# A change to a kernel

A Trainium2 kernel in raw Bass. Each change is traced through the code before it is run; then its result is given, and at the end why.

## The inputs

From the reference program:

~~~python
kernel_name = 'mk_macaron_d1_jaxref_r8_36e828'
_drawn_inputs = setup_inputs
def setup_inputs(seed: int=0):
    np.random.seed(seed)
    _w = jnp.asarray
    def _L0_attn_setup():
        import jax, jax.numpy as jnp
        import numpy as np
        B, N, F, H = (4, 256, 128, 16)
        DH = F // H
        SQRT_D = float(DH) ** 0.5
        key = jax.random.key(seed)
        k1, k2, k3 = jax.random.split(key, 3)
        x = jax.random.normal(k1, (B, N, F), dtype=jnp.float32)
        W_qkv = jax.random.normal(k2, (F, F), dtype=jnp.float32) * (1.0 / np.sqrt(F))
        W_o = jax.random.normal(k3, (F, F), dtype=jnp.float32) * (1.0 / np.sqrt(F))
        return {'x': x, 'W_qkv': W_qkv, 'W_o': W_o}
    _L0_attn_in = _L0_attn_setup()
    def _L0_ffn_setup():
        import jax, jax.numpy as jnp
        import numpy as np
        D, H, E, K = (128, 512, 8, 2)
        B, T = (2, 256)
        def _layernorm(x, g, b, eps=1e-05):
            mu = jnp.mean(x, axis=-1, keepdims=True)
            var = jnp.mean(jnp.square(x - mu), axis=-1, keepdims=True)
            return (x - mu) * jax.lax.rsqrt(var + eps) * g + b
        def _expert(x, g, b, W1, b1, W2, b2, Wo, bo):
            x = _layernorm(x, g, b)
            x1 = x @ W1 + b1
            x2 = jnp.clip(x @ W2 + b2, -20.0, 20.0)
            hidden = jnp.clip(x1 * (x2 * jax.nn.sigmoid(x2)), -10000.0, 10000.0)
            return jnp.clip(hidden @ Wo + bo, -10000.0, 10000.0)
        key = jax.random.key(seed)
        ks = jax.random.split(key, 6)
        s = 0.02
        return {'x': jax.random.normal(ks[0], (B, T, D), jnp.float32), 'ln_g': jnp.ones((D,), jnp.float32), 'ln_b': jnp.zeros((D,), jnp.float32), 'router_w': jax.random.normal(ks[1], (D, E), jnp.float32) * s, 'eg': jnp.ones((E, D), jnp.float32), 'eb': jnp.zeros((E, D), jnp.float32), 'W1': jax.random.normal(ks[2], (E, D, H), jnp.float32) * s, 'b1': jnp.zeros((E, H), jnp.float32), 'W2': jax.random.normal(ks[3], (E, D, H), jnp.float32) * s, 'b2': jnp.zeros((E, H), jnp.float32), 'Wo': jax.random.normal(ks[4], (E, H, D), jnp.float32) * s, 'bo': jnp.zeros((E, D), jnp.float32)}
    _L0_ffn_in = _L0_ffn_setup()
    _d = {'L0_attn_x': _L0_attn_in['x'], 'L0_attn_W_qkv': _L0_attn_in['W_qkv'], 'L0_attn_W_o': _L0_attn_in['W_o'], 'L0_ffn_ln_g': _L0_ffn_in['ln_g'], 'L0_ffn_ln_b': _L0_ffn_in['ln_b'], 'L0_ffn_router_w': _L0_ffn_in['router_w'], 'L0_ffn_eg': _L0_ffn_in['eg'], 'L0_ffn_eb': _L0_ffn_in['eb'], 'L0_ffn_W1': _L0_ffn_in['W1'], 'L0_ffn_b1': _L0_ffn_in['b1'], 'L0_ffn_W2': _L0_ffn_in['W2'], 'L0_ffn_b2': _L0_ffn_in['b2'], 'L0_ffn_Wo': _L0_ffn_in['Wo'], 'L0_ffn_bo': _L0_ffn_in['bo']}
    _x0 = _d['L0_attn_x']
    _d['L0_attn_x'] = jax.random.normal(jax.random.fold_in(jax.random.key(seed), 1), (4, 1024, 128), dtype=_x0.dtype)
    del _x0
    return _d
def setup_inputs(seed=0):
    import zlib
    import numpy as np
    out = dict(_drawn_inputs(seed))
    spreads = {'L0_ffn_ln_g': (1.0, 0.6),
     'L0_ffn_ln_b': (0.0, 0.441),
     'L0_ffn_eg': (1.0, 0.6),
     'L0_ffn_eb': (0.0, 0.8),
     'L0_ffn_b1': (0.0, 0.8),
     'L0_ffn_b2': (0.0, 0.8),
     'L0_ffn_bo': (0.0, 0.1)}
    factors = {'L0_ffn_W1': 6.827, 'L0_ffn_W2': 6.864, 'L0_ffn_Wo': 6.298}
    for name, (base, spread) in spreads.items():
        noise = np.random.default_rng([zlib.crc32(name.encode()), seed]).standard_normal(out[name].shape)
        drawn = base * np.exp(spread * noise) if base else spread * noise
        out[name] = jnp.asarray(drawn.astype(out[name].dtype))
    for name, factor in factors.items():
        out[name] = (out[name] * factor).astype(out[name].dtype)
    return out
~~~

## The kernel

This version passes the check below. Parts that the changes do not touch are left out, as marked.

~~~python
import concourse.bass as bass
from concourse import mybir
from contextlib import ExitStack
F32 = mybir.dt.float32
BF16 = mybir.dt.bfloat16
I32 = mybir.dt.int32
ALU = mybir.AluOpType
ACT = mybir.ActivationFunctionType
AX = mybir.AxisListType
class Tally:
    def __init__(self, sem):
        self.sem, self.value = sem, 0
# ... lines 13 to 19 left out
        self.place, self.emptied, self.last = {}, {}, None
        self.counts = {"act": 0, "dve": 0}
        self.before = {}
    def plan(self, name, emptier):
        assert name not in self.place, name
        self.place[name] = len(self.place) + 1
        self.before[name] = self.last
        self.counts[emptier] += 1
        self.last = self.emptied[name] = (self.by[emptier], self.counts[emptier])
# ... lines 29 to 32 left out
def build_macaron(nc, x, w_qkv, w_o, ln_g, ln_b, router_w, eg, eb, w1, b1, w2, b2, wo, bo, out):
    P = 128
    B, N, F = x.shape
    E, D, H = w1.shape
    HEADS = 16
    DH = F // HEADS
    SCALE = 1.0 / float(DH) ** 0.5
    EPS = 1e-5
    TOPK = 2
    HC = H // P
    BT = N // P
    T = B * BT
    TOKENS = B * N
    X2_LIMIT, LIMIT = 20.0, 10000.0
# ... lines 47 to 59 stand in the diff
    KROWS = MROWS + PARTS
    TEAM = 4
    TEAMS = HEADS // TEAM
    NTEAM = B * TEAMS
    HALF = N // 2
    HT = HALF // P
    OPERANDS = 3
    VS = P // TEAM
    VW = VS // 2
    PROBS = 2 * TEAM
    UNITS = 2 * BT
    UNIT = TEAM
    TURN = UNITS * UNIT
    NSCORES = NTEAM * TURN
    V, G, S, TE, Q = nc.vector, nc.gpsimd, nc.scalar, nc.tensor, nc.sync
    stack = ExitStack()
    with stack:
        def sbuf(name, shape, dt=F32, owner=stack):
            return owner.enter_context(nc.sbuf_tensor(name, shape, dt))
        def semaphore(name):
            return stack.enter_context(nc.semaphore(name))
        x_sb = sbuf("x_sb", [P, T, F])
        record = sbuf("record", [P, E, RECORD])
        ln_g_bc = sbuf("ln_g_bc", [P, F])
        ln_b_bc = sbuf("ln_b_bc", [P, F])
        router_sb = sbuf("router_sb", [P, E])
        identity = sbuf("identity", [P, P])
        before = sbuf("before", [P, P], BF16)
# ... lines 88 to 94 stand in the diff
        tiles_i = sbuf("tiles_i", [1, E], I32)
# ... lines 96 to 107 left out
        class RouteSet:
            def __init__(self, k, owner):
# ... lines 110 to 132 left out
                self.by_dve = semaphore(f"route_dve{k}")
                self.by_pool = semaphore(f"route_pool{k}")
                self.by_act = semaphore(f"route_act{k}")
                self.rows_out = [semaphore(f"rows_out{k}_{j}") for j in range(TOPK)]
        sets = [RouteSet(0, stack)]
        bank = [stack.enter_context(nc.psum_tensor(f"bank{i}", [P, 512], F32)) for i in range(4)]
# ... lines 139 to 150 stand in the diff
        filler = sbuf("filler", [P, BH, ROW], owner=first)
        first.close()
        mixing = ExitStack()
        rec = sbuf("ffn_rec", [P, SLOTS, RECORD], owner=mixing)
        block_rows = sbuf("ffn_block_rows", [P, SLOTS, BH, ROW], owner=mixing)
        block_t = sbuf("ffn_block_t", [P, 2, BLOCK], owner=mixing)
# ... lines 157 to 165 stand in the diff
        rest = xh[:, :, :].rearrange("p t f -> p (t f)")
        xh_t = attn_t = sbuf("att_xh_t", [P, N], owner=minding)
        parts = sbuf("att_parts", [P, PARTS, N], BF16, minding)
        left = sbuf("att_left", [P, OPERANDS, TEAM, N], BF16, minding)
        right = sbuf("att_right", [P, OPERANDS, TEAM, N], BF16, minding)
        values = sbuf("att_values", [P, 2, BT, HEADS, VW], owner=minding)
        neg_max = sbuf("att_neg_max", [P, 2, 2, TEAM, HT], owner=minding)
        max_rest = sbuf("att_max_rest", [TEAM * BT, P], owner=minding)
        max_parts = sbuf("att_max_parts", [TEAM * BT, 2, PARTS, P], BF16, minding)
        probs = sbuf("att_probs", [P, PROBS, HALF], owner=minding)
# ... lines 176 to 185 stand in the diff
        x_in = [semaphore(f"x_in{b}") for b in range(B)]
# ... lines 187 to 193 stand in the diff
        dve_made = semaphore("dve_made")
# ... lines 195 to 197 left out
        fold_act = semaphore("fold_act")
# ... lines 199 to 205 stand in the diff
        combined = semaphore("chunk_combined")
        hidden_ready = semaphore("hidden_ready")
# ... lines 208 to 216 stand in the diff
        blank_dve = semaphore("blank_by_dve")
# ... lines 218 to 229 left out
        exp_done = semaphore("exp_done")
        valued = semaphore("value_products")
        value_copied = semaphore("value_copied")
        out_written = semaphore("out_written")
        route_bank = [SideBank(bank[b], semaphore(f"route_full{b}"), semaphore(f"route_emptied{b}"), None)
                      for b in range(B)]
# ... lines 236 to 241 stand in the diff
        out_rows = out.rearrange("b n f -> (b n) f")
        JOBS = [(0, b, 0, BT, 0) for b in range(B)]
        JOBS += [(1, b, 0, BT, 1 + b) for b in range(B - 1)]
        JOBS += [(1, B - 1, h * HT, HT, B + h) for h in range(2)]
# ... lines 246 to 255 left out
        def by_dve(job, step):
# ... lines 257 to 299 left out
        def plan(slot, *chore):
            chores[slot].append(chore)
# ... lines 302 to 309 left out
        for i in range(NTEAM):
            b, team = divmod(i, TEAMS)
            for half in range(2):
                at = i * TURN + (half + 1) * BT * UNIT + 1
# ... lines 314 to 322 stand in the diff
                for k in range(ROUTE_STEPS):
                    plan(i * TURN + 98 + (0, 4, 7, 29, 31, 33, 37, 41, 59, 62, 66, 70, 80)[k], "route", JOBS[B + b - 1], k)
        for h in range(2):
            at = NTEAM * TURN + 18 if h else (NTEAM - 1) * TURN + BT * UNIT + 1 + 16
# ... lines 327 to 359 left out
        def sync_program():
            Q.dma_start(batch(0), batch_rows(x_rows, 0)).then_inc(x_in[0], 16)
            Q.dma_start(ln_g_bc[:, :], ln_g.unsqueeze(0).to_broadcast([P, F])).then_inc(norm_in, 16)
            Q.dma_start(ln_b_bc[:, :], ln_b.unsqueeze(0).to_broadcast([P, F])).then_inc(norm_in, 16)
            Q.dma_start(router_sb[:, :], router_w).then_inc(norm_in, 16)
            for b in range(1, B):
                Q.dma_start(batch(b), batch_rows(x_rows, b)).then_inc(x_in[b], 16)
            Q.dma_start(vec_rows[0:E, :], eg).then_inc(const_in, 16)
# ... lines 368 to 398 stand in the diff
                if job[0] == k:
                    for lane in set_of(job).rows_out:
                        Q.wait_ge(lane, scattered(job) + 16 * job[3])
            for e in range(E):
                at = Q.value_load(end_i[0:1, e:e + 1], min_val=0, max_val=E * REGION)
                Q.dma_start(rows_dram[k][bass.ds(at, BLOCK), :], filler_dram[:, :]).then_inc(filler_out[k], 16)
# ... lines 405 to 408 left out
            else:
# ... lines 410 to 415 stand in the diff
                if i == 0:
                    Q.wait_ge(filler_out[k], 16 * (E + 1))
                sync_load_rows(k, i)
                if i:
# ... lines 420 to 427 stand in the diff
            expert = Q.value_load(whose_i[0:1, 0, i:i + 1], min_val=0, max_val=E - 1)
            Q.dma_start(rec[:, i % SLOTS, :].unsqueeze(1),
                        record[:, bass.ds(expert, 1), :]).then_inc(block_in[i % SLOTS], 16)
        def sync_load_rows(k, i):
            row = Q.value_load(whose_i[0:1, 1, i:i + 1], min_val=0, max_val=E * REGION)
# ... lines 433 to 444 stand in the diff
                if i + 2 < NTEAM:
                    sync_operands(i + 2)
                for slot in range(i * TURN, (i + 1) * TURN):
# ... lines 448 to 452 left out
        def sync_chore(what, which, step):
            if what == "place" and step == 3:
# ... lines 455 to 464 stand in the diff
                Q.dma_start(q_dram[b, heads], parts[heads, :, :]).then_inc(q_out[h], 16)
# ... lines 466 to 471 left out
        def sync_operands(i):
# ... lines 473 to 478 left out
            else:
                Q.wait_ge(scored, (i - OPERANDS + 1) * TURN)
# ... lines 481 to 505 left out
        def pool_program():
            G.memset(identity[:, :], 0.0).then_inc(pool_made, 1)
            G.wait_ge(pool_made, 1)
            G.affine_select(out=identity[:, :], in_=identity[:, :], compare_op=ALU.not_equal, fill=1.0, base=0,
                            pattern=[[-1, P]], channel_multiplier=1).then_inc(pool_made, 1)
# ... lines 511 to 513 left out
            G.affine_select(out=before[:, :], in_=before[:, :], compare_op=ALU.is_gt, fill=0.0,
                            base=0, pattern=[[1, P]], channel_multiplier=-1)
# ... lines 516 to 527 stand in the diff
            pool_experts(0)
# ... lines 529 to 533 left out
            pool_experts(1)
# ... lines 535 to 540 stand in the diff
            k_ffn, b, t0, nt, _ = job
            r = set_of(job)
            src = x_sb[:, b * BT + t0:b * BT + t0 + nt, :]
            if step in (1, 6):
                G.wait_ge(*by_dve(job, SHIFTED1 if step == 1 else SHIFTED2))
                G.tensor_tensor(r.rstd[:, 0:nt], r.shifted[:, 0:nt], minus_half[:, 0:1].to_broadcast([P, nt]),
                                ALU.pow).then_inc(r.by_pool, 1)
            elif step == 2 and on_pool(job):
# ... lines 549 to 556 left out
                G.tensor_tensor(xf, xf, ln_b_bc[:, :].unsqueeze(1).to_broadcast([P, nt, F]),
                                ALU.add).then_inc(xf_by_pool, 1)
# ... lines 559 to 566 left out
            elif step == 12:
                G.wait_ge(*by_dve(job, PLACED))
                for t in range(nt):
                    for k in range(TOPK):
                        G.indirect_dma_start(rows_dram[k_ffn][:, :],
# ... lines 572 to 588 stand in the diff
            if step == 1:
                G.wait_ge(prep_dve, b + 1)
                G.tensor_tensor(r.rstd[:, 0:BT], r.shifted[:, 0:BT], minus_half[:, 0:1].to_broadcast([P, BT]),
# ... lines 592 to 598 left out
            elif step == 11 and b:
                for h in range(2):
                    G.wait_ge(*att_bank.emptied["prepare", b, 7 + 2 * h])
# ... lines 602 to 631 left out
        def scalar_route(job, step):
# ... lines 633 to 643 left out
            elif step == 10:
                S.wait_ge(*by_dve(job, LED))
# ... lines 646 to 649 left out
        def scalar_turn(k, i):
            n = k * BLOCKS + i
            S.wait_ge(turned, n + 1)
            if i >= 2:
                S.wait_ge(chunked, HC * (n - 1))
            S.copy(block_t[:, n % 2, :], turn_bank[n % 2]).then_inc(turn_copied, 1)
        def scalar_experts(k):
            if k:
                S.wait_ge(*att_bank.emptied["rows", (B - 1, 1), 2])
            else:
                S.wait_ge(fold_dve, 4)
                S.wait_ge(fold_act, 1 + E)
                for job in JOBS[:B]:
                    for lane in set_of(job).rows_out:
# ... lines 664 to 693 stand in the diff
            scalar_blank(0)
# ... lines 695 to 700 left out
            for slot in range(NSCORES):
# ... lines 702 to 705 left out
                S.activation(probs[:, slot % PROBS, :], bank[slot % 2][:, :], ACT.Exp,
                             scale=SCALE).then_inc(exp_done, 1)
# ... lines 708 to 753 left out
        def settle(instruction):
            instruction.then_inc(dve_own.sem, 1)
# ... lines 756 to 765 stand in the diff
                    vector_route(job, step)
            vector_fold()
            vector_lay_out(0)
            vector_experts(0)
# ... lines 770 to 775 stand in the diff
            bias = [record[:, :, at:at + HC] for at in (BIAS1, BIAS2)]
            for k in range(2):
# ... lines 778 to 783 stand in the diff
                            ALU.mult, ALU.add).then_inc(fold_dve, 1)
        def vector_statistics(src, nt, r):
# ... lines 786 to 791 left out
        def vector_route(job, step):
            k_ffn, b, t0, nt, _ = job
            r, side = set_of(job), side_of(job)
            src = x_sb[:, b * BT + t0:b * BT + t0 + nt, :]
            few = slice(0, nt)
            shape = [P, nt, E, E]
            theirs = r.logits[:, few, :].unsqueeze(2).to_broadcast(shape)
            mine = r.logits[:, few, :].unsqueeze(3).to_broadcast(shape)
            if step == 0:
                if k_ffn == 0:
                    V.wait_ge(x_in[b], 16)
# ... lines 803 to 863 left out
            elif step == 11:
# ... lines 865 to 885 left out
                settle(V.reciprocal(r.top[:, 1, few], r.top[:, 0, few]))
                if on_pool(job):
                    V.wait_ge(rows_by_pool, pool_jobs(job))
# ... lines 889 to 897 stand in the diff
            settle(V.tensor_tensor(end_f[:, :], total, region[0:1, :], ALU.add))
            V.tensor_copy(end_i[:, :], end_f[:, :]).then_inc(laid_out, 1)
            settle(V.tensor_scalar(tiles_f[:, :], total, float(BLOCK - 1), None, ALU.add))
# ... lines 901 to 917 left out
            V.tensor_tensor(whose[:, 1, :], whose[:, 1, :], local[:, :], ALU.add)
            settle(V.tensor_scalar(whose[:, 0, :], whose[:, 0, :], float(E - 1), None, ALU.min))
            V.tensor_copy(whose_i[:, :, :], whose[:, :, :]).then_inc(laid_out, 1)
# ... lines 921 to 926 stand in the diff
                V.wait_ge(fold_dve, 4)
                V.wait_ge(filler_made, 16)
                for job in JOBS[:B]:
# ... lines 930 to 980 stand in the diff
                vector_chore(*chore)
# ... lines 982 to 1010 left out
        def vector_chore(what, which, step):
# ... lines 1012 to 1015 left out
            elif what == "finish" and step == 2:
# ... lines 1017 to 1020 left out
                if team == 0 and b:
                    V.wait_ge(*att_bank.full(("rows", (b - 1, half), 0)))
# ... lines 1023 to 1027 left out
            elif what == "rows" and step == 3:
                b, half = which
                rows = batch(b)[:, half * HT:(half + 1) * HT, :]
                V.wait_ge(*att_bank.full(("rows", which, 2)))
                V.tensor_tensor(rows, rows, att_bank.psum[:, :].rearrange("p (t f) -> p t f", f=F),
                                ALU.add).then_inc(att_bank.by["dve"], 1)
            elif what == "prepare":
                vector_prepare(which, step)
        def vector_prepare(b, step):
# ... lines 1037 to 1043 stand in the diff
            elif step == 2 and b == 0:
                V.wait_ge(prep_pool, 1)
# ... lines 1046 to 1049 left out
            elif step == 11 and b == 0:
                for h in range(2):
                    V.wait_ge(*att_bank.emptied["prepare", b, 7 + 2 * h])
# ... lines 1053 to 1129 left out
        def tensor_turn(k, i):
            n = k * BLOCKS + i
            TE.wait_ge(block_in[i % SLOTS], 32 * block_loads(n))
            if i >= 2:
                TE.wait_ge(turn_copied, n - 1)
            for r in range(BH):
                last = TE.transpose(turn_bank[n % 2][:, r * P:(r + 1) * P], block_rows[:, i % SLOTS, r, 0:F],
                                    identity[:, :])
            last.then_inc(turned, 1)
        def tensor_experts(k):
            if k == 0:
                TE.wait_ge(fold_dve, 2)
                for job in JOBS[:B]:
                    TE.wait_ge(*route_bank[job[1]].emptied[job, "tally"])
            else:
                TE.wait_ge(att_bank.by["dve"], att_bank.counts["dve"])
                TE.wait_ge(reduced, MAX_STEPS // 2)
                TE.wait_ge(exp_done, NSCORES)
# ... lines 1148 to 1182 stand in the diff
            TE.transpose(wide[0][:, P:2 * P], o_t[:, 0, P:2 * P], identity[:, :]).then_inc(w_att_turned, 1)
# ... lines 1184 to 1332 left out
~~~

## The check

Each version is built for the chip and then run in the instruction-level simulator with its race detector on. The run must end, and the outputs must be finite and agree with the reference within bounds. A version can fail by a data race, a semaphore race, a deadlock, NaN or inf, wrong values, a read of memory that it has not written, or a refusal by the build. The simulator fills memory that was never written with NaN and refuses most reads of bytes that still belong to an earlier tile. The race detector takes semaphore waits and drains, with what follows from them, as order. Queue order serves between TensorE's matmuls and transposes, except in the row-tile case below; on another engine it does not order a compute instruction's write after an earlier compute instruction's read, whatever the distance. It also counts as data races, when nothing orders them, two engines on one PSUM bank and 32-partition quadrant, reads included; two matmuls from different row tiles of one tiling mode into one bank and quadrant; and two Pool instructions in which different Q7 cores both read or both write the same 16 partitions, the cores being counted from each operand's start partition. A wait on an engine's compute instruction covers its earlier compute instructions. Most reads of SBUF or PSUM bytes last written under another tensor's name are refused, padding included.

## Change 1, to the kernel above

~~~diff
--- before.py
+++ after.py
@@ -47,13 +47,15 @@
     W1, W2, WO = 0, H, 2 * H
     BIAS1, BIAS2, CLIP_LO, CLIP_HI = (3 * H + k * HC for k in range(4))
     BO = 3 * H + 4 * HC
-    RECORD = BO + F
-    GATE, NUMBER, ROW = F, F + 1, F + 2
+    RECORD = BO + 1
+    GATE, GOES, ROW = F, F + 1, F + 2
     BLOCK = 2 * P
     BH = BLOCK // P
     REGION = TOKENS + BLOCK
     BLOCKS = (TOPK * TOKENS - E) // BLOCK + E
     SLOTS = 6
+    YSETS = 3
+    RESULTS = TOPK * TOKENS
     PARTS = 3
     ROWS = DH * PARTS * PARTS
     MROWS = -(-ROWS // 32) * 32
@@ -88,7 +90,7 @@
         ones = sbuf("ones", [P, P], BF16)
         earlier = sbuf("earlier", [P, E, E])
         minus_half = sbuf("minus_half", [P, 1])
-        number = sbuf("number", [P, T])
+        goes = sbuf("goes", [P, T, TOPK], I32)
         region = sbuf("region", [P, E])
         block_f = sbuf("block_f", [1, BLOCKS])
         unit = sbuf("unit", [1, E])
@@ -139,12 +141,12 @@
         wide = [stack.enter_context(nc.psum_tensor(f"wide{i}", [P, 1024], F32)) for i in range(2)]
         first = ExitStack()
         sets.extend(RouteSet(k, first) for k in range(1, B))
-        VEC = 2 * E + 2 * E * HC
+        VEC = 2 * E + 2 * E * HC + E
         vec_rows = sbuf("vec_rows", [VEC, P], owner=first)
         vecs = sbuf("vecs", [P, VEC], owner=first)
         eg_col, eb_col = vecs[:, 0:E], vecs[:, E:2 * E]
-        b_col = [vecs[:, 2 * E:2 * E + E * HC], vecs[:, 2 * E + E * HC:VEC]]
-        numbering = sbuf("numbering", [P, T], I32, first)
+        b_col = [vecs[:, 2 * E + k * E * HC:2 * E + (k + 1) * E * HC] for k in range(2)]
+        bo_col = vecs[:, VEC - E:VEC]
         regions = sbuf("regions", [P, E], I32, first)
         blocks_i = sbuf("blocks_i", [1, BLOCKS], I32, first)
         spares_i = sbuf("spares_i", [P, BH], I32, first)
@@ -157,9 +159,13 @@
         x2c = sbuf("ffn_x2c", [P, 2, BLOCK], owner=mixing)
         silu = sbuf("ffn_silu", [P, 2, BLOCK], owner=mixing)
         hidden = sbuf("ffn_hidden", [P, 2, HC, BLOCK], owner=mixing)
-        y = sbuf("ffn_y", [P, 2, BH, F], owner=mixing)
-        number_i = sbuf("ffn_number_i", [P, 2, BH], I32, mixing)
+        y_t = sbuf("ffn_y_t", [P, 2, BLOCK], owner=mixing)
+        y = sbuf("ffn_y", [P, YSETS, BH, F], owner=mixing)
         mixing.close()
+        ending = ExitStack()
+        CHUNKS, CT = 2 * B, T // (2 * B)
+        last_y = sbuf("last_y", [P, CHUNKS, CT, TOPK, F], owner=ending)
+        ending.close()
         minding = ExitStack()
         xh = sbuf("att_xh", [P, BT, F], owner=minding)
         q_t = sbuf("att_q_t", [P, N], owner=minding)
@@ -176,10 +182,11 @@
         o_t = sbuf("att_o_t", [P, 2, HALF], owner=minding)
         inv_sum = sbuf("att_inv_sum", [P, HT, TEAM], owner=minding)
         attn = sbuf("att_attn", [P, BT, F], owner=minding)
+        mixed = [sbuf("att_mixed", [P, BT, F], owner=minding), xh]
         minding.close()
         rows_dram = [nc.dram_tensor(f"rows{k}_dram", [E * REGION + BLOCK, ROW], F32) for k in range(2)]
         filler_dram = nc.dram_tensor("filler_dram", [BLOCK, ROW], F32)
-        sum_dram = [nc.dram_tensor(f"sum{k}_dram", [TOKENS + BLOCK, F], F32) for k in range(2)]
+        y_dram = [nc.dram_tensor(f"y{k}_dram", [RESULTS + BLOCK, F], F32) for k in range(2)]
         q_dram = nc.dram_tensor("q_parts_dram", [B, P, PARTS, N], BF16)
         q_copies_dram = nc.dram_tensor("q_copies_dram", [B, PARTS, P, PARTS, N], BF16)
         max_dram = nc.dram_tensor("max_parts_dram", [NTEAM, 2, PARTS, TEAM, HALF], BF16)
@@ -187,7 +194,6 @@
         norm_in = semaphore("norm_and_router_in")
         const_in = semaphore("const_in")
         expert_in = [semaphore(f"expert_in{e}") for e in range(E)]
-        x_in_sum = [semaphore(f"x_into_sum{k}") for k in range(2)]
         filler_made = semaphore("filler_made")
         filler_out = [semaphore(f"filler_out{k}") for k in range(2)]
         pool_made = semaphore("pool_made")
@@ -199,7 +205,7 @@
         fold_dve = semaphore("fold_dve")
         laid_out = semaphore("laid_out")
         block_in = [semaphore(f"block_in{s}") for s in range(SLOTS)]
-        added_at = [semaphore(f"added{r}") for r in range(BH)]
+        scattered_y = [semaphore(f"y_scattered{r}") for r in range(YSETS)]
         chunked = semaphore("chunk_products")
         clipped = semaphore("chunk_clipped")
         silu_done = semaphore("silu_done")
@@ -208,9 +214,14 @@
         turned = semaphore("block_turned")
         turn_copied = semaphore("block_turn_copied")
         product = semaphore("second_product")
-        summed = semaphore("y_from_psum")
+        biased = semaphore("y_biased")
         y_clipped = semaphore("y_clipped")
+        turned_back = semaphore("y_turned_back")
         weighed = semaphore("y_weighed")
+        last_in = [semaphore(f"last_y_in{k}") for k in range(8)]
+        last_added = semaphore("last_added")
+        mixed_in = semaphore("mixed_in")
+        mixed_added = semaphore("mixed_added")
         w_att_in = semaphore("attention_weights_in")
         w_att_turned = semaphore("attention_weights_turned")
         w_att_copied = semaphore("attention_weights_copied")
@@ -236,6 +247,11 @@
         att_bank = SideBank(bank[2], semaphore("side_full"), semaphore("side_by_act"), semaphore("side_by_dve"))
         def batch_rows(tensor, b):
             return tensor[b * N:(b + 1) * N, :].rearrange("(p t) f -> p t f", p=P)
+        def results(k, b):
+            rows = y_dram[k][b * TOPK * N:(b + 1) * TOPK * N, :]
+            return rows.rearrange("(p t k) f -> p t k f", p=P, k=TOPK)
+        def y_scatters(n, r):
+            return 16 * BH * len(range(r, n, YSETS))
         def batch(b):
             return x_sb[:, b * BT:(b + 1) * BT, :]
         x_rows = x.rearrange("b n f -> (b n) f")
@@ -314,9 +330,10 @@
                 for k, wait in enumerate((1, 5, 7)):
                     plan(at + wait, "finish", (i, half), k)
                 if team == TEAMS - 1:
-                    for k, wait in enumerate((9, 10, 13, 15, 17)[:5 if half else 4]):
+                    for k, wait in enumerate((9, 10, 13, 15)):
                         plan(at + wait, "rows", (b, half), k)
             if team == 0 and b + 1 < B:
+                plan(i * TURN + 2, "mix", b + 1, 0)
                 for k, wait in enumerate((21, 23, 26, 46, 48, 50, 52, 54, 56, 58, 60, 62, 88, 90, 92, 94, 96)):
                     plan(i * TURN + wait, "prepare", b + 1, k)
             if team == 0 and b:
@@ -368,31 +385,36 @@
             Q.dma_start(vec_rows[E:2 * E, :], eb).then_inc(const_in, 16)
             Q.dma_start(vec_rows[2 * E:2 * E + E * HC, :],
                         b1.rearrange("e (c p) -> (e c) p", p=P)).then_inc(const_in, 16)
-            Q.dma_start(vec_rows[2 * E + E * HC:VEC, :],
+            Q.dma_start(vec_rows[2 * E + E * HC:2 * E + 2 * E * HC, :],
                         b2.rearrange("e (c p) -> (e c) p", p=P)).then_inc(const_in, 16)
-            Q.dma_start(record[:, :, BO:BO + F], bo.unsqueeze(0).to_broadcast([P, E, F])).then_inc(const_in, 16)
+            Q.dma_start(vec_rows[VEC - E:VEC, :], bo).then_inc(const_in, 16)
             for e in range(E):
                 Q.dma_start(record[:, e, W1:W1 + H], w1[e]).then_inc(expert_in[e], 16)
                 Q.dma_start(record[:, e, W2:W2 + H], w2[e]).then_inc(expert_in[e], 16)
                 Q.dma_start(record[:, e, WO:WO + H].rearrange("p (c d) -> p c d", d=F),
                             wo[e].rearrange("(c p) d -> p c d", p=P)).then_inc(expert_in[e], 16)
-            Q.dma_start(sum_dram[0][0:TOKENS, :], x_rows).then_inc(x_in_sum[0], 16)
-            Q.wait_ge(dve_made, 1)
+            Q.wait_ge(pool_made, 4)
             Q.dma_start(filler_dram[:, :].rearrange("(p r) c -> p r c", r=BH), filler[:, :, :]).then_inc(filler_made, 16)
             Q.wait_ge(filler_made, 16)
             for k in range(2):
                 Q.dma_start(rows_dram[k][E * REGION:E * REGION + BLOCK, :], filler_dram[:, :]).then_inc(filler_out[k], 16)
             sync_experts(0)
-            for r in range(BH):
-                Q.wait_ge(added_at[r], 16 * BLOCKS)
-            for b in range(B):
-                Q.dma_start(batch(b), batch_rows(sum_dram[0], b)).then_inc(x_in[b], 16)
+            sync_results_written(0)
             sync_attention()
             sync_experts(1)
-            for r in range(BH):
-                Q.wait_ge(added_at[r], 32 * BLOCKS)
-            Q.dma_start(out_rows, sum_dram[1][0:TOKENS, :]).then_inc(out_written, 16)
-            Q.wait_ge(out_written, 16)
+            sync_results_written(1)
+            for n in range(CHUNKS):
+                b, h = divmod(n, 2)
+                Q.dma_start(last_y[:, n, :, :, :], results(1, b)[:, h * CT:(h + 1) * CT, :, :]).then_inc(last_in[n], 16)
+            for n in range(CHUNKS):
+                b, h = divmod(n, 2)
+                Q.wait_ge(last_added, 2 * n + 2)
+                Q.dma_start(batch_rows(out_rows, b)[:, h * CT:(h + 1) * CT, :],
+                            batch(b)[:, h * CT:(h + 1) * CT, :]).then_inc(out_written, 16)
+            Q.wait_ge(out_written, 16 * CHUNKS)
+        def sync_results_written(k):
+            for r in range(YSETS):
+                Q.wait_ge(scattered_y[r], y_scatters((k + 1) * BLOCKS, r))
         def sync_experts(k):
             Q.wait_ge(laid_out, 2 * k + 1)
             for job in JOBS:
@@ -410,6 +432,7 @@
                 Q.wait_ge(valued, NTEAM * UNITS)
                 Q.wait_ge(*att_bank.emptied["rows", (B - 1, 1), 2])
                 Q.wait_ge(value_copied, 2 * NTEAM)
+                Q.wait_ge(mixed_added, 2 * B)
             for i in range(SLOTS):
                 if i == 0:
                     sync_load_record(k, i)
@@ -420,8 +443,7 @@
                     sync_load_record(k, i)
             for i in range(BLOCKS - SLOTS):
                 n = k * BLOCKS + i
-                Q.wait_ge(weighed, n + 1)
-                Q.wait_ge(product, n + 1)
+                Q.wait_ge(scattered_y[n % YSETS], y_scatters(n + 1, n % YSETS))
                 sync_load_rows(k, i + SLOTS)
                 sync_load_record(k, i + SLOTS)
         def sync_load_record(k, i):
@@ -433,12 +455,12 @@
             Q.dma_start(block_rows[:, i % SLOTS, :, :], rows_dram[k][bass.ds(row, BLOCK), :]
                         .rearrange("(p r) c -> p r c", r=BH)).then_inc(block_in[i % SLOTS], 16)
         def sync_attention():
-            Q.wait_ge(combined, HC * BLOCKS)
-            Q.wait_ge(summed, BLOCKS)
+            sync_mixed(0)
             Q.dma_start(o_t[:, 0, 0:P], w_qkv).then_inc(w_att_in, 16)
             Q.dma_start(o_t[:, 0, P:2 * P], w_o).then_inc(w_att_in, 16)
             sync_prepare(0, 12)
             sync_operands(1)
+            sync_mixed(1)
             for chore in first_chores:
                 sync_chore(*chore)
             for i in range(NTEAM):
@@ -455,10 +477,13 @@
                 sync_place(which)
             elif what == "prepare" and step == 12:
                 sync_prepare(which, step)
-            elif what == "rows" and step == 4:
-                b = which[0]
-                Q.wait_ge(*att_bank.emptied["rows", which, 2])
-                Q.dma_start(batch_rows(sum_dram[1], b), batch(b)).then_inc(x_in_sum[1], 16)
+                if which + 1 < B:
+                    sync_mixed(which + 1)
+        def sync_mixed(b):
+            if b:
+                Q.wait_ge(mixed_added, 2 * b)
+            for k in range(TOPK):
+                Q.dma_start(mixed[k][:, :, :], results(0, b)[:, :, k, :]).then_inc(mixed_in, 16)
         def sync_prepare(b, step):
             Q.wait_ge(split_done, b + 1)
             for h, heads in enumerate((slice(0, TEAM * DH), slice(TEAM * DH, P))):
@@ -516,12 +541,14 @@
             pool_settle(G.memset(earlier[:, :, :], 1.0))
             G.affine_select(out=earlier[:, :, :], in_=earlier[:, :, :], compare_op=ALU.is_gt,
                             fill=0.0, base=0, pattern=[[1, E], [-1, E]], channel_multiplier=0)
-            G.iota(numbering[:, :], pattern=[[N, B], [1, BT]], base=0, channel_multiplier=BT)
+            G.iota(goes[:, :, :], pattern=[[TOPK * N, B], [1, BT * TOPK]], base=0, channel_multiplier=BT * TOPK)
             G.iota(regions[:, :], pattern=[[REGION, E]], base=0, channel_multiplier=0)
             G.iota(blocks_i[:, :], pattern=[[1, BLOCKS]], base=0, channel_multiplier=0)
-            G.iota(spares_i[:, :], pattern=[[1, BH]], base=TOKENS, channel_multiplier=BH)
+            G.iota(spares_i[:, :], pattern=[[1, BH]], base=RESULTS, channel_multiplier=BH)
             G.memset(unit[:, :], 1.0)
             G.memset(filler[:, :, :], 0.0).then_inc(pool_made, 1)
+            G.wait_ge(pool_made, 3)
+            G.tensor_copy(filler[:, :, GOES].bitcast(I32), spares_i[:, :]).then_inc(pool_made, 1)
             for job, step in skewed():
                 if job:
                     pool_route(job, step)
@@ -535,6 +562,11 @@
         def pool_chore(what, which, step):
             if what == "prepare":
                 pool_prepare(which, step)
+            elif what == "mix":
+                G.wait_ge(mixed_in, 16 * TOPK * (which + 1))
+                for k in range(TOPK):
+                    G.wait_ge(mixed_added, 2 * which + k)
+                    G.tensor_tensor(batch(which), batch(which), mixed[k][:, :, :], ALU.add).then_inc(mixed_added, 1)
             elif what == "route":
                 pool_route(which, step)
         def pool_route(job, step):
@@ -572,17 +604,14 @@
                                              bass.IndirectOffsetOnAxis(ap=r.place_i[:, k, t:t + 1], axis=0),
                                              r.rows[:, t, k, :], None).then_inc(r.rows_out[k], 16)
         def pool_experts(k):
-            G.wait_ge(x_in_sum[k], 16 if k == 0 else 16 * B)
             for i in range(BLOCKS):
                 n = k * BLOCKS + i
                 G.wait_ge(weighed, n + 1)
-                if n:
-                    G.wait_ge(added_at[0], 16 * n)
-                    G.wait_ge(added_at[1], 16 * n)
                 for r in range(BH):
-                    G.indirect_dma_start(sum_dram[k][:, :],
-                                         bass.IndirectOffsetOnAxis(ap=number_i[:, n % 2, r:r + 1], axis=0),
-                                         y[:, n % 2, r, :], None, compute_op=ALU.add).then_inc(added_at[r], 16)
+                    G.indirect_dma_start(y_dram[k][:, :],
+                                         bass.IndirectOffsetOnAxis(
+                                             ap=block_rows[:, i % SLOTS, r, GOES:GOES + 1].bitcast(I32), axis=0),
+                                         y[:, n % YSETS, r, :], None).then_inc(scattered_y[n % YSETS], 16)
         def pool_prepare(b, step):
             r = sets[0]
             src = batch(b)
@@ -664,30 +693,47 @@
                         S.wait_ge(lane, 16 * BT)
             scalar_turn(k, 0)
             for i in range(BLOCKS):
-                m = k * BLOCKS + i
-                for c in range(HC):
-                    n = m * HC + c
-                    S.wait_ge(clipped, n + 1)
-                    if n >= 2:
-                        S.wait_ge(combined, n - 1)
-                    S.activation(silu[:, n % 2, :], x2c[:, n % 2, :], ACT.Silu,
-                                 bias=rec[:, i % SLOTS, BIAS2 + c:BIAS2 + c + 1]).then_inc(silu_done, 1)
-                    if c == 0 and i + 1 < BLOCKS:
-                        scalar_turn(k, i + 1)
-                    if c == HC - 1 and i:
-                        scalar_weigh(k, i - 1)
+                scalar_silu(k, i, 0)
+                if i + 1 < BLOCKS:
+                    scalar_turn(k, i + 1)
+                if i >= 2:
+                    scalar_weigh(k, i - 2)
+                scalar_silu(k, i, 1)
+                scalar_silu(k, i, 2)
+                if i:
+                    scalar_bias(k, i - 1)
+                scalar_silu(k, i, 3)
+            scalar_weigh(k, BLOCKS - 2)
+            scalar_bias(k, BLOCKS - 1)
             scalar_weigh(k, BLOCKS - 1)
+        def scalar_silu(k, i, c):
+            n = (k * BLOCKS + i) * HC + c
+            S.wait_ge(clipped, n + 1)
+            if n >= 2:
+                S.wait_ge(combined, n - 1)
+            S.activation(silu[:, n % 2, :], x2c[:, n % 2, :], ACT.Silu,
+                         bias=rec[:, i % SLOTS, BIAS2 + c:BIAS2 + c + 1]).then_inc(silu_done, 1)
+        def scalar_bias(k, i):
+            n, s = k * BLOCKS + i, i % SLOTS
+            S.wait_ge(product, n + 1)
+            if n >= 2:
+                S.wait_ge(turned_back, n - 1)
+            S.activation(y_t[:, n % 2, :], y_bank[n % 2], ACT.Identity,
+                         bias=rec[:, s, BO:BO + 1]).then_inc(biased, 1)
         def scalar_weigh(k, i):
             n, s = k * BLOCKS + i, i % SLOTS
-            S.wait_ge(y_clipped, n + 1)
-            S.activation(y[:, n % 2, 0, :], y[:, n % 2, 0, :], ACT.Copy, scale=block_rows[:, s, 0, GATE:GATE + 1])
-            S.activation(y[:, n % 2, 1, :], y[:, n % 2, 1, :], ACT.Copy,
-                         scale=block_rows[:, s, 1, GATE:GATE + 1]).then_inc(weighed, 1)
+            S.wait_ge(turned_back, n + 1)
+            if n >= YSETS:
+                S.wait_ge(scattered_y[n % YSETS], y_scatters(n, n % YSETS))
+            for r in range(BH):
+                last = S.activation(y[:, n % YSETS, r, :], back_bank[n % 2][:, r * P:(r + 1) * P], ACT.Copy,
+                                    scale=block_rows[:, s, r, GATE:GATE + 1])
+            last.then_inc(weighed, 1)
         def scalar_attention():
             S.wait_ge(combined, HC * BLOCKS)
             S.wait_ge(product, BLOCKS)
-            for r in range(BH):
-                S.wait_ge(added_at[r], 16 * BLOCKS)
+            for r in range(YSETS):
+                S.wait_ge(scattered_y[r], y_scatters(BLOCKS, r))
             S.wait_ge(w_att_turned, 1)
             S.copy(wqkv_t[:, :], wide[0][:, 0:P])
             S.copy(wo_t[:, :], wide[0][:, P:2 * P]).then_inc(w_att_copied, 1)
@@ -756,10 +802,8 @@
             V.wait_ge(dve_own.sem, dve_own.up())
         def vector_program():
             V.wait_ge(pool_made, 3)
-            V.tensor_copy(number[:, :], numbering[:, :])
             V.tensor_copy(region[:, :], regions[:, :])
-            V.tensor_copy(block_f[:, :], blocks_i[:, :])
-            V.tensor_copy(filler[:, :, NUMBER], spares_i[:, :]).then_inc(dve_made, 1)
+            V.tensor_copy(block_f[:, :], blocks_i[:, :]).then_inc(dve_made, 1)
             V.wait_ge(dve_made, 1)
             for job, step in skewed():
                 if job:
@@ -770,6 +814,7 @@
             vector_attention()
             vector_lay_out(1)
             vector_experts(1)
+            vector_last_sums()
         def vector_fold():
             V.wait_ge(fold_act, 1)
             V.wait_ge(fold_pe, 1 + E)
@@ -778,6 +823,7 @@
                 V.tensor_tensor(bias[k], wide[1][:, k * 512:k * 512 + E * HC].rearrange("p (e c) -> p e c", c=HC),
                                 b_col[k].rearrange("p (e c) -> p e c", c=HC), ALU.add).then_inc(fold_dve, 1)
             V.wait_ge(fold_dve, 2)
+            V.tensor_copy(record[:, :, BO], bo_col)
             V.tensor_scalar(record[:, :, CLIP_LO:CLIP_LO + HC], bias[1], -1.0, -X2_LIMIT,
                             ALU.mult, ALU.add).then_inc(fold_dve, 1)
             V.tensor_scalar(record[:, :, CLIP_HI:CLIP_HI + HC], bias[1], -1.0, X2_LIMIT,
@@ -889,9 +935,8 @@
                 V.tensor_scalar(r.rows[:, few, 0, GATE], r.top[:, 1, few], 0.5, None, ALU.mult)
                 V.scalar_tensor_tensor(r.rows[:, few, 1, GATE], r.top[:, 1, few], 0.5, r.ratio[:, few],
                                        ALU.mult, ALU.mult)
-                V.tensor_copy(r.rows[:, few, :, NUMBER],
-                              number[:, b * BT + t0:b * BT + t0 + nt].unsqueeze(2).to_broadcast([P, nt, TOPK])
-                              ).then_inc(r.by_dve, 1)
+                V.tensor_copy(r.rows[:, few, :, GOES].bitcast(I32),
+                              goes[:, b * BT + t0:b * BT + t0 + nt, :]).then_inc(r.by_dve, 1)
         def vector_lay_out(k):
             ended = [j for j in JOBS if j[0] == k][-1]
             total = set_of(ended).counts[0:1, ended[3], :]
@@ -921,6 +966,7 @@
         chunk_bank = [bank[0], bank[1], bank[2], wide[0][:, 0:512]]
         y_bank = [bank[3][:, 0:BLOCK], wide[1][:, 0:BLOCK]]
         turn_bank = [wide[0][:, 512:512 + BLOCK], wide[1][:, 512:512 + BLOCK]]
+        back_bank = [bank[3][:, BLOCK:2 * BLOCK], wide[1][:, BLOCK:2 * BLOCK]]
         def vector_experts(k):
             if k == 0:
                 V.wait_ge(fold_act, 1 + E)
@@ -930,51 +976,61 @@
                     for lane in set_of(job).rows_out:
                         V.wait_ge(lane, 16 * BT)
             for i in range(BLOCKS):
-                m = k * BLOCKS + i
-                s = i % SLOTS
-                for c in range(HC):
-                    n = m * HC + c
-                    V.wait_ge(chunked, n + 1)
-                    if n >= 2:
-                        V.wait_ge(silu_done, n - 1)
-                    V.tensor_scalar(x2c[:, n % 2, :], chunk_bank[n % 4][:, 0:BLOCK],
-                                    rec[:, s, CLIP_LO + c:CLIP_LO + c + 1], rec[:, s, CLIP_HI + c:CLIP_HI + c + 1],
-                                    ALU.max, ALU.min).then_inc(clipped, 1)
-                    if (i, c) != (0, 0):
-                        vector_combine(n - 1, (i if c else i - 1) % SLOTS)
-                    if c == HC - 1 and i:
-                        vector_add_block(k, i - 1)
-            vector_combine((k + 1) * BLOCKS * HC - 1, (BLOCKS - 1) % SLOTS)
-            vector_add_block(k, BLOCKS - 1)
-        def vector_combine(n, s):
-            m, c = divmod(n, HC)
+                vector_clip(k, i, 0)
+                if i:
+                    vector_combine(k, i - 1, 3)
+                    vector_clip_hidden(k, i - 1)
+                vector_clip(k, i, 1)
+                vector_combine(k, i, 0)
+                vector_clip(k, i, 2)
+                vector_combine(k, i, 1)
+                vector_combine(k, i, 2)
+                if i:
+                    vector_clip_y(k, i - 1)
+                vector_clip(k, i, 3)
+            vector_combine(k, BLOCKS - 1, 3)
+            vector_clip_hidden(k, BLOCKS - 1)
+            vector_clip_y(k, BLOCKS - 1)
+        def vector_clip(k, i, c):
+            n, s = (k * BLOCKS + i) * HC + c, i % SLOTS
+            V.wait_ge(chunked, n + 1)
+            if n >= 2:
+                V.wait_ge(silu_done, n - 1)
+            V.tensor_scalar(x2c[:, n % 2, :], chunk_bank[n % 4][:, 0:BLOCK],
+                            rec[:, s, CLIP_LO + c:CLIP_LO + c + 1], rec[:, s, CLIP_HI + c:CLIP_HI + c + 1],
+                            ALU.max, ALU.min).then_inc(clipped, 1)
+        def vector_combine(k, i, c):
+            m, s = k * BLOCKS + i, i % SLOTS
+            n = m * HC + c
             V.wait_ge(silu_done, n + 1)
             if c == 0 and m >= 2:
                 V.wait_ge(product, m - 1)
             V.scalar_tensor_tensor(hidden[:, m % 2, c, :], chunk_bank[n % 4][:, BLOCK:2 * BLOCK],
                                    rec[:, s, BIAS1 + c:BIAS1 + c + 1], silu[:, n % 2, :],
                                    ALU.add, ALU.mult).then_inc(combined, 1)
-            if c == HC - 1:
-                V.wait_ge(combined, n + 1)
-                V.tensor_scalar(hidden[:, m % 2, :, :], hidden[:, m % 2, :, :], LIMIT, -LIMIT,
-                                ALU.min, ALU.max).then_inc(hidden_ready, 1)
-        def vector_add_block(k, i):
-            n, s = k * BLOCKS + i, i % SLOTS
-            mine = y[:, n % 2, :, :]
-            V.wait_ge(product, n + 1)
-            if n >= 2:
-                V.wait_ge(added_at[0], 16 * (n - 1))
-                V.wait_ge(added_at[1], 16 * (n - 1))
-            V.tensor_tensor(mine, y_bank[n % 2].rearrange("p (r f) -> p r f", f=F),
-                            rec[:, s, BO:BO + F].unsqueeze(1).to_broadcast([P, BH, F]), ALU.add).then_inc(summed, 1)
-            V.wait_ge(summed, n + 1)
-            V.tensor_scalar(mine, mine, LIMIT, -LIMIT, ALU.min, ALU.max)
-            V.tensor_copy(number_i[:, n % 2, :], block_rows[:, s, :, NUMBER]).then_inc(y_clipped, 1)
+        def vector_clip_hidden(k, i):
+            m = k * BLOCKS + i
+            V.wait_ge(combined, HC * (m + 1))
+            V.tensor_scalar(hidden[:, m % 2, :, :], hidden[:, m % 2, :, :], LIMIT, -LIMIT,
+                            ALU.min, ALU.max).then_inc(hidden_ready, 1)
+        def vector_clip_y(k, i):
+            n = k * BLOCKS + i
+            V.wait_ge(biased, n + 1)
+            V.tensor_scalar(y_t[:, n % 2, :], y_t[:, n % 2, :], LIMIT, -LIMIT,
+                            ALU.min, ALU.max).then_inc(y_clipped, 1)
+        def vector_last_sums():
+            for n in range(CHUNKS):
+                b, h = divmod(n, 2)
+                rows = batch(b)[:, h * CT:(h + 1) * CT, :]
+                V.wait_ge(last_in[n], 16)
+                for k in range(TOPK):
+                    V.tensor_tensor(rows, rows, last_y[:, n, :, k, :], ALU.add).then_inc(last_added, 1)
+                    V.wait_ge(last_added, 2 * n + k + 1)
         def vector_attention():
             V.wait_ge(product, BLOCKS)
             V.wait_ge(weighed, BLOCKS)
-            for r in range(BH):
-                V.wait_ge(added_at[r], 16 * BLOCKS)
+            for r in range(YSETS):
+                V.wait_ge(scattered_y[r], y_scatters(BLOCKS, r))
             vector_blank(0)
             V.memset(bank[3][:, :], 0.0).then_inc(blank_dve, 1)
             for chore in PREPARED:
@@ -1037,7 +1093,12 @@
             r = sets[0]
             src = batch(b)
             if step == 0:
-                V.wait_ge(x_in[b], 32)
+                if b == 0:
+                    V.wait_ge(mixed_in, 16 * TOPK)
+                    for k in range(TOPK):
+                        V.tensor_tensor(src, src, mixed[k][:, :, :], ALU.add).then_inc(mixed_added, 1)
+                        V.wait_ge(mixed_added, k + 1)
+                V.wait_ge(mixed_added, 2 * b + 2)
                 vector_statistics(src, BT, r)
                 V.tensor_scalar(r.shifted[:, :], r.mean_var[:, :, 1], 1.0, EPS,
                                 ALU.mult, ALU.add).then_inc(prep_dve, 1)
@@ -1148,35 +1209,51 @@
                 TE.wait_ge(att_bank.by["act"], att_bank.counts["act"])
             tensor_turn(k, 0)
             for i in range(BLOCKS):
-                m, s = k * BLOCKS + i, i % SLOTS
-                TE.wait_ge(turn_copied, m + 1)
-                for c in range(HC):
-                    n = m * HC + c
-                    both = chunk_bank[n % 4]
-                    if n >= 4:
-                        TE.wait_ge(combined, n - 3)
-                    TE.matmul(both[:, 0:BLOCK], rec[:, s, W2 + c * P:W2 + (c + 1) * P], block_t[:, m % 2, :],
-                              start=True, stop=True)
-                    TE.matmul(both[:, BLOCK:2 * BLOCK], rec[:, s, W1 + c * P:W1 + (c + 1) * P], block_t[:, m % 2, :],
-                              start=True, stop=True).then_inc(chunked, 1)
-                    if c == 0 and i + 1 < BLOCKS:
-                        tensor_turn(k, i + 1)
-                    if c == HC - 1 and i:
-                        tensor_second(k, i - 1)
+                TE.wait_ge(turn_copied, k * BLOCKS + i + 1)
+                tensor_chunk(k, i, 0)
+                if i >= 2:
+                    tensor_turn_back(k, i - 2)
+                if i + 1 < BLOCKS:
+                    tensor_turn(k, i + 1)
+                tensor_chunk(k, i, 1)
+                tensor_chunk(k, i, 2)
+                if i:
+                    tensor_second(k, i - 1)
+                tensor_chunk(k, i, 3)
+            tensor_turn_back(k, BLOCKS - 2)
             tensor_second(k, BLOCKS - 1)
+            tensor_turn_back(k, BLOCKS - 1)
+        def tensor_chunk(k, i, c):
+            m, s = k * BLOCKS + i, i % SLOTS
+            n = m * HC + c
+            both = chunk_bank[n % 4]
+            if n >= 4:
+                TE.wait_ge(combined, n - 3)
+            TE.matmul(both[:, 0:BLOCK], rec[:, s, W2 + c * P:W2 + (c + 1) * P], block_t[:, m % 2, :],
+                      start=True, stop=True)
+            TE.matmul(both[:, BLOCK:2 * BLOCK], rec[:, s, W1 + c * P:W1 + (c + 1) * P], block_t[:, m % 2, :],
+                      start=True, stop=True).then_inc(chunked, 1)
         def tensor_second(k, i):
             n, s = k * BLOCKS + i, i % SLOTS
             TE.wait_ge(hidden_ready, n + 1)
             if n >= 2:
-                TE.wait_ge(summed, n - 1)
+                TE.wait_ge(biased, n - 1)
+            for c in range(HC):
+                last = TE.matmul(y_bank[n % 2], rec[:, s, WO + c * F:WO + (c + 1) * F], hidden[:, n % 2, c, :],
+                                 start=(c == 0), stop=(c == HC - 1))
+            last.then_inc(product, 1)
+        def tensor_turn_back(k, i):
+            n = k * BLOCKS + i
+            TE.wait_ge(y_clipped, n + 1)
+            if n >= 2:
+                TE.wait_ge(weighed, n - 1)
             for r in range(BH):
-                for c in range(HC):
-                    last = TE.matmul(y_bank[n % 2][:, r * F:(r + 1) * F], hidden[:, n % 2, c, r * P:(r + 1) * P],
-                                     rec[:, s, WO + c * F:WO + (c + 1) * F], start=(c == 0), stop=(c == HC - 1))
-            last.then_inc(product, 1)
+                last = TE.transpose(back_bank[n % 2][:, r * P:(r + 1) * P], y_t[:, n % 2, r * P:(r + 1) * P],
+                                    identity[:, :])
+            last.then_inc(turned_back, 1)
         def tensor_attention():
             TE.wait_ge(w_att_in, 32)
-            TE.wait_ge(summed, BLOCKS)
+            TE.wait_ge(weighed, BLOCKS)
             TE.wait_ge(combined, HC * BLOCKS)
             TE.wait_ge(turn_copied, BLOCKS)
             TE.transpose(wide[0][:, 0:P], o_t[:, 0, 0:P], identity[:, :])
~~~

### Trace

1. Hunks in order.
 - Constants: `RECORD = BO + 1`, `GOES`, `YSETS = 3`, `RESULTS`.
 - `number` becomes int32 `goes`. `VEC` grows by E for `bo_col`.
 - SBUF: `y_t`, `y` of three sets, `last_y`, `mixed` (`att_mixed` and `xh`).
 - DRAM: `y_dram` replaces `sum_dram`.
 - Semaphores: `scattered_y`, `biased`, `turned_back`, `last_in`, `last_added`, `mixed_in`, `mixed_added`; gone are `added_at`, `summed`, `x_in_sum`.
 - Chores: "mix" added, "rows" step 4 dropped.
 - Sync: bo into `vec_rows`, filler waits, result loads, slot release.
 - Pool: iota, filler tail, mix, plain scatters.
 - Scalar: bias and weigh. Vector: loop reorder, last sums. TensorE: second product transposed, turn back through `back_bank`.

2. Sizes. N=1024, B=4, T=32, BT=8, E=8, HC=4. `RESULTS`=8192; `BLOCKS` = 8184//256+8 = 39. BO = 1552, record 1553 floats. `mixing` changes by -3048+2048+1024-16 = +8 bytes. `minding` gains 4096 while `record` loses 4064; `goes` adds 128 net. Growth is about 160 bytes in the attention phase. RouteSet is left out, so no total can be formed.

3. Row numbers. The iota gives b*2048 + p*16 + (2t+k). `results` splits `(p t k)` with p=128, so row p*16+2t+k of batch b. These agree. An int32 copy on VectorE is exact below 2^24, as the Trainium skill says; 8447 is the maximum. `pool_made` reaches 3 at the filler memset and 4 at the GOES copy, and Sync waits for 4. Every real result row is scattered exactly once, so later loads read written DRAM.

4. bo. `vec_rows[80:88]` gives `bo_col` with feature on the partition. The second product is now `lhsT = WO[h,f]`, moving `hidden[h,token]`, so output partition is the feature and `bias=rec[:, s, BO:BO+1]` fits. `record[:, :, BO]` is copied before the instruction that makes `fold_dve` 3, so a wait for 4 covers it. The transpose of `vec_rows` is left out.

5. Does the loop deadlock? For block i, TensorE runs chunk0, turn_back(i-2), turn(i+1), chunk1, chunk2, second(i-1), chunk3. second(i-1) needs `clip_hidden(i-1)`, which Vector reaches after clip(i,0) and combine(i-1,3). bias(i-1) follows silu(i,2), whose clip precedes Vector's `clip_y(i-1)`. combine(i,2) also precedes that wait and needs only silu(i,2). turn_back(i-2) needs `clip_y(i-2)`, done in trip i-1. Tail: turn_back(37), second(38), turn_back(38) meet weigh(37), bias(38), weigh(38). No cycle.

6. PSUM: `y_bank[n%2]` and `back_bank[n%2]` share a bank. Can Scalar read one half while TensorE writes the other?
 - bias(n) waits `turned_back >= n-1`, so turn_back(n-2) is over; turn_back(n) follows biased, then y_clipped.
 - weigh(n) against second(n+2): second needs `hidden_ready` n+3, hence silu(n+2,3), issued on Scalar after weigh(n) in trip n+2. A wait covers earlier Scalar work.
 - At the end second(38) uses the even bank; weigh(36) precedes silu(38,1).
 The bank stays clean. The first_mm clear hits bits, not data, and each group is contiguous.

7. Slots. Sync reloads slot i after `y_scatters(n+1, n%3)`, which includes both DMAs of block n; these follow weigh, bias, product. `y` set: weigh(3) waits `scattered_y[0] >= y_scatters(3,0)` = 32, block 0's two scatters. weigh(39) waits 16*2*13 = 416. The next increments of that semaphore follow this wait, so counts are unambiguous.

8. Mixing. For batch 0 Vector waits `mixed_in` 32 and adds twice. `sync_mixed(1)` follows `sync_prepare(0,12)`, which waits `split_done` 1 and `mixed_added` 2, before overwriting `xh`. Pool's mix(1) waits `mixed_in` 64, `mixed_added` 2 then 3. Vector's statistics of batch b wait `2*b + 2`. Steps 13 to 16 of prepare are left out; nothing printed reads `xh` there. `Q.wait_ge(mixed_added, 2 * B)` guards the reuse for k=1.

9. End. `last_y` overlays `rec`; its loads follow all scatters. Each chunk's adds wait `last_in[n]`, and stores wait `2*n+2`. Eight semaphores serve eight chunks. This closes.

10. The removed wait. Formerly Pool held `added_at` 16*n before block n's scatters. Now only `G.wait_ge(weighed, n + 1)` remains. Do two blocks' scatters hit the same rows? Real rows are unique. Filler row j carries `RESULTS + j`, `spares_i` being base 8192 plus 2p+r. A partial block with c tokens holds filler rows 0 to 255-c and writes rows 8192 onward. A wholly spare block writes all 256 spare rows.

11. How far apart are such blocks? Eight experts share 8192 results; 39 is the worst-case block count, so usually a few spare blocks remain at the end, next to the last expert's partial block. Suppose 36 to 38 are spare: each writes 8192..8447.

12. Is there an order between scatter 37 and scatter 36? weigh(37) waits `scattered_y[37%3]`, set 1, through block 34. Block 38 waits on set 2, through 35. So block n is ordered after n-3, not after n-1 or n-2. Sync's waits on scatters can reach the chain only through the reload of a slot six blocks later. The Trainium skill states that DMAs, even on one queue, are ordered only by the completion semaphore. The two writes to the same DRAM rows are unordered. Their values are never read, so outputs stay right.

13. Does the detector see it? Passing code has many unordered indirect scatters into `rows_dram`, all at distinct rows. That fits either resolved row addresses or no tracking of the indirect side; it cannot settle which.

14. Forecast: the local handshakes, banks and layouts hold. The one fault found is the write-after-write on the spare rows of `y_dram`, present on the same input-determined blocks every run. If indirect rows are resolved, a data race is reported; if not, the version passes. The stated check names DRAM and accepts only waits as order, which tilts the forecast slightly to a race.

Verdict before the run: it fails with a data race (chance of passing: 48 in 100).

### Result

The version failed with a data race.

~~~text
RaceCondition: Single-core race (core 0)
WRITE(y0_dram) without proper synchronization with prior op WRITE(y0_dram) that updates y_scattered2 to 368, but this WRITE only waited on y_scattered2 >= 352. Both are SDMA packets (numbered per (queue, engine) ring, over the whole run, in the order their producers registered them): prior is packet #134 on SWDGE queue 0 (qPoolDynamic) engine 3; current is packet #136 on SWDGE queue 0 (qPoolDynamic) engine 0: different SDMA engines of one queue, and nothing but a waited semaphore orders packets across engines. Remedy: wait the earlier DMA's semaphore before issuing the later one, or keep every [cut]
Prior Instruction I-3545 :  PL DMACopy out=[dt.float32@y0_dram_set:[[128, 8448], [1, 128]]] in=[dt.float32@ffn_y_set+512:[[768, 128], [1, 128]], dt.int32@ffn_block_rows_set+1429:[[1560, 128], [1, 1]], R[Pool_last_index_3543]] queue=qPoolDynamic mode=Copy oob_is_err=True cce_op=AluOpType.bypass single_packet=False ant_dge_precooked=False  update:S[y_scattered2]+=16
Current Instruction I-3552 :  PL DMACopy out=[dt.float32@y0_dram_set:[[128, 8448], [1, 128]]] in=[dt.float32@ffn_y_set:[[768, 128], [1, 128]], dt.int32@ffn_block_rows_set+129:[[1560, 128], [1, 1]], R[Pool_last_index_3550]] queue=qPoolDynamic mode=Copy oob_is_err=True cce_op=AluOpType.bypass single_packet=False ant_dge_precooked=False  update:S[y_scattered0]+=16
~~~

## Trying a fix

Step 12 found it: the prior `WRITE(y0_dram)`, block 35, raises `y_scattered2` to 368; block 36's current write inherits only 352, block 32's count. `pool_experts` must wait for block n-1's scatters, which also covers n-2; renumbering would need separate spare rows for successive spare blocks.

~~~diff
--- before.py
+++ after.py
@@ -608,4 +608,6 @@
                 n = k * BLOCKS + i
                 G.wait_ge(weighed, n + 1)
+                if i:
+                    G.wait_ge(scattered_y[(n - 1) % YSETS], y_scatters(n, (n - 1) % YSETS))
                 for r in range(BH):
                     G.indirect_dma_start(y_dram[k][:, :],
~~~

Each block's scatters now start after both scatters of the block before have landed, so spare rows are written in order. The awaited count includes every increment issued so far on that semaphore, and the next comes after the wait; Pool awaits only its own earlier DMAs, so no cycle arises. The two phases use different `y_dram` tensors. Mixing through `xh` and the attention overlay have not yet been reached, and left-out prepare steps could still hide a fault. Chance of passing: 77 in 100.

The patched version passed the check.

The run confirms that the new wait in `pool_experts` removes the race, and that nothing behind it fails the check; the patched version was not run on a chip. It cures the fault with more order than needed: successive blocks with only real rows wait too, so the overlap of their scatters is given up. Another place to mend, not run, is the filler's numbering from `spares_i`, so that nearby blocks differ in spare rows.

## Why change 1 failed

The deciding rule, on the Trainium skill's DMA page, is that only a waited completion semaphore orders DMAs across engines. Before the change `G.wait_ge(added_at[0], 16 * n)` and its twin ordered successive blocks. On a chip the unpatched rows are equally unordered, but `results` never reads them, so by the code the outputs would be unharmed (not run).

The trace in hindsight. The forecast was right. Steps 10 and 12 decided it, and both hold. Step 11 supposed 36 to 38 spare as an illustration; the colliding pair was 35 and 36, by the same mechanism. The result settles step 13's doubt: the detector does compare the rows that indirect scatters reach. Step 14 is wrong about the stated check: it does not name DRAM, and it takes drains and, between TensorE's matmuls and transposes except in the row-tile case, queue order as order too. Steps 2, 4 and 8 rested partly on left-out lines; the patched version's pass bears out their outcome.

To carry over. When waits between scatters go, check whether any destination row, padding included, repeats across scatters left unordered: unique real rows do not make the spare rows unique.
